# A change to a kernel

A Trainium2 kernel in raw Bass. Each change is traced through the code before it is run; then its result is given, and at the end why.

## The inputs

From the reference program:

~~~python
kernel_name = 'mk_xattn_ffn_d4_seqx_r8_df6a52'
~~~

The reference program's inputs, by name, type and shape:

~~~text
x: float32 [8, 56, 256]
ctx_2048: float32 [8, 1500, 256]
itok_BxS_0_1023: int32 [8, 56]
mask_BxS2_bk0: bool [8, 1500]
mask_BxS2_ff1: float32 [8, 1500]
L0_xattn_W_kvc: float32 [256, 64]
L0_xattn_W_dq: float32 [256, 96]
L0_xattn_W_uq: float32 [96, 2048]
L0_xattn_W_qr: float32 [96, 1024]
L0_xattn_W_uk: float32 [64, 2048]
L0_xattn_W_kr: float32 [64, 64]
L0_xattn_W_uv: float32 [64, 2048]
L0_xattn_W_o: float32 [2048, 256]
L0_ffn_W1: float32 [1024, 256]
L0_ffn_W2: float32 [256, 1024]
L1_ffn_gate_w: float32 [16, 256]
L1_ffn_expert_gate_up: float32 [16, 352, 256]
L1_ffn_expert_down: float32 [16, 256, 176]
L1_ffn_shared_gate_up: float32 [1408, 256]
L1_ffn_shared_down: float32 [256, 704]
L1_ffn_shared_gate_vec: float32 [1, 256]
L2_xattn_Wq: float32 [256, 256]
L2_xattn_bq: float32 [256]
L2_xattn_Wk: float32 [256, 256]
L2_xattn_bk: float32 [256]
L2_xattn_Wv: float32 [256, 256]
L2_xattn_bv: float32 [256]
L2_xattn_Wqf: float32 [64, 16]
L2_xattn_Wkf: float32 [64, 16]
L2_xattn_Wo: float32 [256, 256]
L2_xattn_bo: float32 [256]
L2_ffn_w_gate: float32 [704, 256]
L2_ffn_w_up: float32 [704, 256]
L2_ffn_w_down: float32 [256, 704]
L2_ffn_up_reorder_index: int32 [256]
L2_ffn_down_reorder_index: int32 [704]
L3_xattn_Wq: float32 [256, 2048]
L3_xattn_Wk: float32 [256, 2048]
L3_xattn_Wv: float32 [256, 2048]
L3_xattn_Wo: float32 [2048, 256]
L3_ffn_gate_w: float32 [256, 8]
L3_ffn_w_gate_up: float32 [8, 256, 1024]
L3_ffn_w_down: float32 [8, 512, 256]
L3_ffn_shared_gate_up: float32 [256, 1024]
L3_ffn_shared_down: float32 [512, 256]
~~~

## The kernel

This version passes the check below. Parts that the changes do not touch are left out, as marked.

~~~python
from contextlib import ExitStack
import numpy as np
import concourse.bass as bass
from concourse import mybir
F32 = mybir.dt.float32
BF16 = mybir.dt.bfloat16
I32 = mybir.dt.int32
U32 = mybir.dt.uint32
U8 = mybir.dt.uint8
ACT = mybir.ActivationFunctionType
ALU = mybir.AluOpType
AXIS = mybir.AxisListType
REDUCE = bass.bass_isa.ReduceOp
P = 128
B, S, D = 8, 56, 256
SP = 64
PAIRS = B // 2
T = B * SP
TOK = B * S
DC = D // P
LK = 1500
KT, KP = 12, 125
# ... lines 23 to 26 left out
DMA = 16
# ... lines 28 to 39 left out
class Core:
# ... lines 41 to 54 left out
        self.psum = ctx.enter_context(nc.psum_tensor("psum", [P, 8, 512], F32))
# ... lines 56 to 118 left out
    def ln_vector(self, dve, link, k):
# ... lines 120 to 128 left out
        for i in range(PAIRS):
            dve.tensor_scalar(self.xn_rows[:, i, :], self.x_rows[:, i, :], self.mean_var[:, i, 0:1],
                              self.rstd[:, i:i + 1], ALU.subtract, ALU.mult).then_inc(self.ln_rows, 1)
# ... lines 132 to 135 left out
    def keep_busy(self, pe, n, bank=5):
# ... lines 137 to 145 left out
    def ln_scalar(self, act, k):
        act.wait_ge(self.ln_turned, self.turn_of[k] + 1)
        for c in range(DC):
            act.copy(self.xn_cols[:, c, :], self.psum[:, c, :]).then_inc(self.ln_cols, 1)
# ... lines 150 to 152 left out
    return eng.bass.Fori(first, end, 1, engines=(eng.engine,), hint_back_edge=True)
# ... lines 154 to 157 left out
def store(core):
    dram = core.dram
    stored = core.sem("stored")
    with core.nc.Block(no_gpsimd_drain=True) as block:
        def write(eng, k):
            for b in range(k, B, 2):
                eng.dma_start(dram["out"][b], core.x_rows[k * SP:k * SP + S, b // 2, :]).then_inc(stored, DMA)
# ... lines 165 to 171 left out
H, HD = 16, 128
KVC, QC, R = 64, 96, 64
# ... lines 174 to 177 left out
HH = H // 2
ROW0 = GQ * HH
def window_attention(core):
    nc, dram, ps = core.nc, core.dram, core.psum
    k_ln = core.new_norm()
    dve0, Z = core.dve_n, AHEAD
    scale = 1.0 / float(np.sqrt(np.float32(HD + R)))
    ctx = ExitStack()
    with ctx:
# ... lines 187 to 189 left out
        w_kvc_t = sb("w_kvc_t", [KVC, D])
        w_kr2 = sb("w_kr2", [KVC, 2 * R])
        w_key = sb("w_key", [P, DC, P])
        w_key_sw = sb("w_key_sw", [P, DC, R])
# ... lines 194 to 196 left out
        w_abs = sb("w_abs", [QC, H * KVC])
# ... lines 198 to 200 left out
        q_lat = sb("q_lat", [QC, T])
# ... lines 202 to 230 left out
        lat = sb("lat", [P, HH, T])
# ... lines 232 to 237 left out
        fold_in = sem("w_fold_in")
# ... lines 239 to 250 left out
        comp_mm = sem("w_comp_mm")
        comp_ready = sem("w_comp_ready")
        q_mm = sem("w_q_mm")
        q_rot = sem("w_q_rot")
        q_abs = sem("w_q_abs")
        q_staged = sem("w_q_staged")
        score_mm = sem("w_score_mm")
# ... lines 258 to 268 left out
        def load_rows(eng, k):
            eng.wait_ge(zeroed, 1)
            for b in range(k, B, 2):
                eng.dma_start(core.x_rows[k * SP:k * SP + S, b // 2, :], dram["x"][b]).then_inc(x_loaded, DMA)
        @block.sync
        def _(sp):
            sp.dma_start(core.ident[:, :], dram["c_ident"]).then_inc(core.const_ready, DMA)
            load_rows(sp, 1)
            sp.dma_start(w_kvc_t[:, :], dram["w_kvc_t"]).then_inc(fold_in, DMA)
            sp.dma_start(w_kr2[:, :], dram["w_kr2"]).then_inc(fold_in, DMA)
            sp.dma_start(w_dq[:, :, :], dram["w_dq"]).then_inc(down_in, DMA)
            sp.dma_start(w_key[:, :, 0:KVC], dram["w_kvc"]).then_inc(fold_in, DMA)
# ... lines 281 to 288 left out
        def _(pool):
            pool.wait_ge(halves, 1)
            core.ln_pool(pool, k_ln)
            pool.sem_inc(q_staged, Z)
# ... lines 293 to 303 left out
            pool.wait_ge(q_abs, 1 + 2 * HH)
            for b in range(B):
                pool.wait_ge(score_mm, Z + b - 1)
                pool.tensor_copy(q_now[:, b % 2, :, :, :], q_cat[:, b * GROUPS:(b + 1) * GROUPS, :, :]) \
                    .then_inc(q_staged, 1)
                if b + 2 < B:
                    pool.wait_ge(got_turned, Z + b + 1)
                    gather(b + 2)
        @block.tensor
# ... lines 313 to 323 stand in the diff
            for h in range(H):
                ins = pe.matmul(ps[0:QC, 3 + h // 8, (h % 8) * KVC:(h % 8 + 1) * KVC],
                                w_uq_t[:, h, :], w_uk_t[:, h, :], start=True, stop=True)
            ins.then_inc(comp_mm, 1)
            pe.wait_ge(core.ln_cols, core.cols_ready(k_ln))
            pe.wait_ge(down_in, DMA)
            for c in range(DC):
# ... lines 331 to 339 stand in the diff
                    pe.wait_ge(q_rot, 2 * (j - 1))
                    pe.wait_ge(q_abs, 1 + 2 * (j - 1))
                bank = 3 * (j % 2)
                pe.matmul(packed(ps[:, bank, 0:TOK]), w_abs[:, j * P:(j + 1) * P], lq, start=True, stop=True)
# ... lines 344 to 346 left out
                ins.then_inc(q_mm, 1)
            def value_output(a):
                if a:
                    pe.wait_ge(comp_ready, 4)
                for j in range(4 * a, 4 * a + 4):
                    for k in range(2):
                        ins = pe.matmul(ps[k * KVC:(k + 1) * KVC, 6 + j // 2 % 2, (j % 2) * D:(j % 2 + 1) * D],
                                        w_uv_t[:, j + k * HH, :], w_o[:, j + k * HH, :], start=True, stop=True)
                ins.then_inc(comp_mm, 1)
# ... lines 356 to 386 left out
            def score(b):
# ... lines 388 to 390 left out
                pe.wait_ge(q_staged, Z + b + 1)
# ... lines 392 to 397 left out
                ins.then_inc(score_mm, 1)
# ... lines 399 to 425 left out
            pe.wait_ge(q_abs, 1 + 2 * HH)
# ... lines 427 to 430 left out
            pe.wait_ge(comp_ready, 5)
# ... lines 432 to 448 left out
        def _(act):
            load_rows(act, 0)
            for dst, src in ((w_uq_t, "w_uq_t"), (w_uk_t, "w_uk_t")):
# ... lines 452 to 467 stand in the diff
                    act.copy(q_cat[0:KVC, :, 2 * j + k, :],
                             ps[k * KVC:(k + 1) * KVC, 3 * (j % 2), 0:TOK]
                             .rearrange("p (n q) -> p n q", q=GQ)).then_inc(q_abs, 1)
            def value_output(a):
                act.wait_ge(comp_mm, 3 + a)
                act.copy(w_vo[:, 4 * a:4 * a + 4, :].rearrange("p j n -> p (j n)"),
                         ps[:, 6:8, :].rearrange("p a n -> p (a n)")).then_inc(comp_ready, 1)
            def turned_rows(b):
# ... lines 476 to 479 left out
                for c in range(2):
                    act.copy(got_t[:, c, :], ps[:, c, 0:gt]).then_inc(got_t_ready, 1)
            def latent_keys(b):
# ... lines 483 to 486 left out
                act.copy(keys[0:KVC, b % 2, :], ps[0:KVC, 3, 0:gt]).then_inc(key_latent, 1)
            def values(b):
# ... lines 489 to 492 left out
                act.copy(vals[:, b % 2, :, :],
                         ps[0:GR, 2, :].rearrange("p (g k) -> p g k", g=GROUPS)[:, :, 0:KVC]) \
# ... lines 495 to 504 left out
            def turned_probs(b):
                for k in range(2):
                    act.wait_ge(prob_turned, Z + 2 * b + k + 1)
                    act.wait_ge(lat_mm, Z + b)
                    act.copy(prob_t[:, k, :], ps[0:GR, k, 0:GROUPS * ROW0]).then_inc(prob_t_ready, 1)
# ... lines 510 to 524 left out
        def _(dve):
            link = InOrder(dve, core.dve_step, dve0)
            for x in (key_ready, score_sb, maxed, normed, lat_ready):
                dve.sem_inc(x, Z)
# ... lines 529 to 535 stand in the diff
            link(dve.tensor_scalar(row_f[:, :], seg_k[:, :], win_k[:, 0:1], 0.0, ALU.add, ALU.max))
            link(dve.tensor_scalar(row_c[:, :], row_f[:, :], float(LK - 1), None, ALU.min))
            dve.tensor_tensor(rows_at[:, :], row_c[:, :], seq_row[:, :], ALU.add).then_inc(rows_known, 1)
# ... lines 539 to 549 left out
            for j in range(HH):
                bank = 3 * (j % 2)
                dve.wait_ge(q_mm, 2 + j)
                link(dve.tensor_tensor(packed(rope_a[:, :]), packed(ps[:, bank + 1, 0:TOK]),
                                       rope_q[:, 0:1, :].to_broadcast([P, B, S]), ALU.mult))
                link(dve.tensor_tensor(packed(rope_b[:, :]), packed(ps[:, bank + 2, 0:TOK]),
                                       rope_q[:, 1:2, :].to_broadcast([P, B, S]), ALU.mult))
                for k in range(2):
                    r = slice(k * R, (k + 1) * R)
                    dve.tensor_tensor(q_cat[KVC:P, :, 2 * j + k, :],
                                      rope_a[r, :].rearrange("p (n q) -> p n q", q=GQ),
# ... lines 561 to 566 stand in the diff
                dve.wait_ge(got_turned, Z + b + 1)
                dve.wait_ge(key_ready, Z + b)
                dve.tensor_copy(got_t[:, 2, :], ps[:, 2, 0:gt]).then_inc(got_t_ready, 1)
            def rotary_keys(b):
# ... lines 571 to 574 left out
                link(dve.tensor_tensor(key_sin[KVC:P, :], ps[0:R, 4, 0:gt], got_t[0:R, 2, :], ALU.mult))
                dve.wait_ge(val_mm, Z + b - 1)
                dve.wait_ge(key_latent, Z + b + 1)
                link(dve.tensor_tensor(keys[KVC:P, b % 2, :], ps[KVC:P, 3, 0:gt], got_t[KVC:P, 2, :], ALU.mult))
                dve.tensor_tensor(keys[KVC:P, b % 2, :], keys[KVC:P, b % 2, :], key_sin[KVC:P, :], ALU.add) \
                    .then_inc(key_ready, 1)
            def scored(b):
                if b >= B:
                    return
                dve.wait_ge(score_mm, Z + b + 1)
# ... lines 585 to 629 left out
def lookup_ffn(core):
    nc, dram, ps = core.nc, core.dram, core.psum
    k_ln = core.new_norm()
    dve0 = core.dve_n
    ctx = ExitStack()
    with ctx:
# ... lines 636 to 674 left out
        def _(act):
            core.ln_scalar(act, k_ln)
# ... lines 677 to 681 left out
        def _(dve):
# ... lines 683 to 685 left out
            for f in range(FT0):
# ... lines 687 to 692 left out
                dve.tensor_scalar(t, t, ROUND, None, ALU.subtract).then_inc(rounded, 1)
# ... lines 694 to 699 left out
NH2, HD2, FD2 = 16, 16, 64
HP = NH2 // 2
VW = 2 * HD2
# ... lines 703 to 708 stand in the diff
F32R = mybir.dt.float32r
def split(x, y):
    (x_hi, x_lo), (y_hi, y_lo) = x, y
    return (x_hi, y_hi), (x_hi, y_lo), (x_lo, y_hi)
def memory_attention_and_features(core):
    nc, dram, ps = core.nc, core.dram, core.psum
    k_ln = core.new_norm()
    dve0, pool0, Z = core.dve_n, core.pool_n, AHEAD
    fp8 = core.fp8_weights
    ctx = ExitStack()
    with ctx:
# ... lines 720 to 724 left out
        ctx_r = sb("ctx_r", [KP, 2, KT, D])
# ... lines 726 to 770 left out
        def _(sp):
# ... lines 772 to 777 left out
            with sp.Fori(1, PAIRS) as n:
# ... lines 779 to 782 left out
                sp.wait_ge(score_mm, Z + n)
# ... lines 784 to 791 left out
        def _(pool):
            core.ln_pool(pool, k_ln)
            pool.sem_inc(q_staged, Z)
            pool.wait_ge(core.ln_cols, core.cols_ready(k_ln))
            link = InOrder(pool, core.pool_step, pool0)
            for n in range(PAIRS):
                pool.wait_ge(score_mm, Z + n)
                pool.tensor_copy(q_pair[:, :, :], core.xn_cols[:, :, n * P:(n + 1) * P]).then_inc(q_staged, 1)
# ... lines 800 to 805 left out
        def _(pe):
# ... lines 807 to 809 left out
            def scores(n):
                pe.wait_ge(q_staged, Z + n + 1)
# ... lines 812 to 814 left out
                if n:
                    pe.wait_ge(feat_act, Z + 2 * KT * 2 * n - 4)
                for m in range(3):
                    if n and m == 2:
                        pe.wait_ge(feat_act, Z + 2 * KT * 2 * n - 3)
# ... lines 820 to 824 left out
                ins.then_inc(score_mm, 1)
            def turn_probs(n):
                pe.wait_ge(exped, Z + n + 1)
                pe.wait_ge(feat_act, Z + 2 * KT * (2 * n + 1) - 4)
# ... lines 829 to 872 left out
            def features(b, u):
                if u == 0:
                    pe.wait_ge(k_lo_ready, Z + 6 * (b + 1))
                for x in range(2):
                    t = 2 * u + x
                    if u > 0:
                        pe.wait_ge(feat_act, Z + 2 * KT * b + 4 * u + 2 * x - 4)
# ... lines 880 to 892 left out
            def add_sums(b, u):
                if u == 0:
                    pe.wait_ge(sum_sb, Z + b)
                pe.wait_ge(feat_act, Z + 2 * KT * b + 4 * (u + 1))
# ... lines 897 to 904 left out
            def key_sums(b):
                pe.wait_ge(key_summed, Z + KT * (b + 1))
# ... lines 907 to 940 left out
        def _(act):
            for s in (exped, turned_sb, t_hi_ready, k_hi_ready, feat_act, sum_sb):
                act.sem_inc(s, Z)
            def split_context(b, n, k):
                act.wait_ge(v_mm, Z + ROUNDS * b)
                act.wait_ge(t_in[k], DMA * (n + 1))
                for c in range(DC):
                    act.copy(t_hi[:, c, :], ctx_t[:, k, c, :]).then_inc(t_hi_ready, 1)
# ... lines 949 to 951 left out
            for full, hi, _lo in w_splits:
                act.copy(hi, full).then_inc(w_hi_ready, 1)
# ... lines 954 to 962 left out
            def rounds(b):
                for u in range(ROUNDS):
                    act.wait_ge(sum_mm, Z + (ROUNDS + 1) * b + u - 1)
                    act.wait_ge(key_summed, Z + KT * b + 2 * (u - 1))
                    for x in range(2):
                        act.wait_ge(feat_mm, Z + KT * b + 2 * u + x + 1)
# ... lines 969 to 976 left out
            def keep_sums(b):
                act.wait_ge(sum_mm, Z + (ROUNDS + 1) * (b + 1))
                act.wait_ge(sum_turned, Z + b)
                act.copy(sums_sb[:, :], ps[:, 7, :]).then_inc(sum_sb, 1)
# ... lines 981 to 991 left out
        def _(dve):
# ... lines 993 to 998 left out
            def split_context(b, k):
                for c in range(DC):
                    dve.wait_ge(t_hi_ready, Z + DC * b + c + 1)
                    dve.tensor_tensor(t_lo[:, c, :], ctx_t[:, k, c, :], t_hi[:, c, :].bitcast(F32),
                                      ALU.subtract).then_inc(t_lo_ready, 1)
            split_context(0, 0)
            for y, (full, hi, lo) in enumerate(w_splits):
                dve.wait_ge(w_hi_ready, y + 1)
                dve.tensor_tensor(lo, full, hi.bitcast(F32), ALU.subtract).then_inc(w_lo_ready, 1)
            def mask_scores(n):
# ... lines 1009 to 1014 left out
                dve.wait_ge(score_mm, Z + n + 1)
# ... lines 1016 to 1032 left out
            def peaks(t):
                if t == 0:
                    dve.wait_ge(core.fp8_rows_in, DMA * 2 * FT2)
                    dve.wait_ge(core.fp8_down_in, DMA)
# ... lines 1037 to 1049 stand in the diff
                k = ps[:, 3, 2 * P:4 * P].rearrange("p (h w) -> p h w", w=QUAD)
                dst = kv_sums[:, b, :, :]
                lo, hi = slice(0, FD2), slice(FD2, P)
# ... lines 1053 to 1056 left out
            def sequence(b, each_tile=None):
                dve.wait_ge(v_sb, Z + ROUNDS * b)
                dve.wait_ge(key_summed, Z + KT * b)
                link(dve.tensor_copy(mask_now[:, :], mask2[:, b, :]))
                for e in range(6):
                    dve.wait_ge(k_hi_ready, Z + 6 * b + e + 1)
                    at = slice((e % 3) * KN, (e % 3 + 1) * KN)
                    dve.scalar_tensor_tensor(k_lo[:, e // 3, at], ps[:, 4 + e % 3, 0:KN],
                                             b_k[:, e // 3:e // 3 + 1], k_hi[:, e // 3, at].bitcast(F32),
                                             ALU.add, ALU.subtract).then_inc(k_lo_ready, 1)
                    if e == 2 and b % 2 == 0:
                        row_max()
                    if e == 2 and b:
                        keep_kv(b - 1)
                for u in range(ROUNDS):
                    t = 2 * u
                    dve.wait_ge(v_mm, Z + ROUNDS * b + u + 1)
                    dve.wait_ge(sum_mm, Z + (ROUNDS + 1) * b + u - 1)
                    dve.tensor_tensor(v_now[:, u % 2, :, :, :],
                                      ps[0:KP, 3, :].rearrange("p (x h e) -> p x h e", x=2, h=HP),
                                      mask_now[:, t:t + 2].unsqueeze(2).unsqueeze(3)
                                      .to_broadcast([KP, 2, HP, VW]), ALU.mult).then_inc(v_sb, 1)
                    for x in range(2):
                        dve.wait_ge(feat_act, Z + 2 * KT * b + 4 * u + 2 * x + 2)
                        if t + x == 0:
                            dve.wait_ge(sum_mm, Z + (ROUNDS + 1) * b)
                            dve.wait_ge(w_lo_ready, len(weights))
                            dve.tensor_scalar(feat_sum[:, :, :], feat[:, 0, 0, :, :], mask_now[:, 0:1], None,
                                              ALU.mult).then_inc(key_summed, 1)
                        else:
                            dve.wait_ge(key_summed, Z + KT * b + t + x)
                            dve.scalar_tensor_tensor(feat_sum[:, :, :], feat[:, u % 2, x, :, :],
                                                     mask_now[:, t + x:t + x + 1], feat_sum[:, :, :],
                                                     ALU.mult, ALU.add).then_inc(key_summed, 1)
                        if each_tile:
                            each_tile(t + x)
# ... lines 1093 to 1099 stand in the diff
                    add_out(n)
                elif n + 1 < PAIRS:
                    mask_scores(n + 1)
            keep_kv(B - 1)
            core.dve_n = link.n
def linear_attention(core):
    nc, dram, ps = core.nc, core.dram, core.psum
    k_ln = core.new_norm()
    dve0 = core.dve_n
    ctx = ExitStack()
    with ctx:
# ... lines 1111 to 1125 left out
        w_in, q_mm, q_sb, feat_mm, feat_sb, att_mm, divided, turned, turned_sb, out_mm = (sem("l_" + n) for n in (
# ... lines 1127 to 1141 left out
        def _(pe):
# ... lines 1143 to 1146 left out
            for g in range(2):
# ... lines 1148 to 1150 left out
                ins.then_inc(q_mm, 1)
# ... lines 1152 to 1182 left out
        def _(act):
            core.ln_scalar(act, k_ln)
            act.wait_ge(w_in, n_in)
            for g in range(2):
                act.wait_ge(q_mm, g + 1)
# ... lines 1188 to 1193 left out
            for c in range(DC):
                act.copy(vals_t[:, c, :], ps[:, 4 + c, :]).then_inc(turned_sb, 1)
# ... lines 1196 to 1225 left out
FT2 = -(-FF2 // P)
# ... lines 1227 to 1231 left out
FP8_TILES = 2 * FT2 + DC
# ... lines 1233 to 1235 left out
class Fp8Weights:
# ... lines 1237 to 1239 left out
        self.core = core
# ... lines 1241 to 1249 left out
        core = self.core
# ... lines 1251 to 1253 left out
        core = self.core
# ... lines 1255 to 1267 left out
    def find_scales(self, dve, link):
        fp8_scales(dve, link, self.peak[:, :], self.scale[:, :], self.inv[:, :])
    def find_exponents(self, dve, link, n):
        w, hi = self.tile(n)
        link(dve.tensor_scalar(w, w, self.inv[:, n:n + 1], None, ALU.mult))
        dve.tensor_scalar(hi.bitcast(U32), w.bitcast(U32), EXPONENT, None, ALU.bitwise_and) \
            .then_inc(self.core.fp8_exponents, 1)
    def round(self, pool, link, n):
        core = self.core
# ... lines 1277 to 1284 left out
        pool.tensor_tensor(w, w, unit, ALU.subtract).then_inc(core.fp8_rounded, 1)
def quantised_ffn(core):
    nc, dram, ps = core.nc, core.dram, core.psum
    k_ln = core.new_norm(turned=False)
    dve0, pool0 = core.dve_n, core.pool_n
    ctx = ExitStack()
    with ctx:
        def sb(name, shape, dt=F32):
            return ctx.enter_context(nc.sbuf_tensor("q_" + name, shape, dt))
        fp8 = core.fp8_weights
# ... lines 1295 to 1332 left out
        def _(pe):
            n = 0
            pe.wait_ge(core.fp8_rounded, FP8_TILES)
# ... lines 1336 to 1361 left out
            pe.wait_ge(w_cols_ready, 3 * FT2)
# ... lines 1363 to 1396 left out
        def _(act):
# ... lines 1398 to 1412 left out
            for c in range(DC):
                act.copy(xq_cols[:, c, :], ps[:, c, :]).then_inc(x_cols_ready, 1)
# ... lines 1415 to 1422 left out
            for i in range(PAIRS):
# ... lines 1424 to 1427 left out
                act.copy(hid_cols[:, i % 2, 4, :], ps[:, b + 1, 0:P]).then_inc(core.act_step, 1)
# ... lines 1429 to 1431 left out
        def _(dve):
# ... lines 1433 to 1435 left out
            def exponents(v, e):
                link(dve.tensor_scalar(e.bitcast(U32), v.bitcast(U32), EXPONENT, None, ALU.bitwise_and))
                link(dve.tensor_scalar(e, e, FP8_LEAST, FP8_ROUND, ALU.max, ALU.mult))
# ... lines 1439 to 1456 left out
            for i in range(PAIRS):
                dve.tensor_tensor(xq[:, i, :], xq[:, i, :], x_unit[:, i, :], ALU.subtract).then_inc(x_quant, 1)
# ... lines 1459 to 1472 left out
            for i in range(PAIRS):
# ... lines 1474 to 1477 left out
                dve.tensor_tensor(hid[:, i, :], hid[:, i, :], unit[:, :], ALU.subtract).then_inc(hid_quant, 1)
# ... lines 1479 to 1489 left out
RT = H * S // P
WS = 4
def full_attention(core):
    nc, dram, ps = core.nc, core.dram, core.psum
    k_ln = core.new_norm()
    dve0, Z = core.dve_n, AHEAD
    ctx = ExitStack()
    with ctx:
# ... lines 1498 to 1503 left out
        q_tile = sb("q_tile", [P, 2, DC, P])
        q_hi = sb("q_hi", [P, 2, DC, P], F32R)
        q_lo = sb("q_lo", [P, 2, DC, P], F32R)
# ... lines 1507 to 1541 left out
        turns = H // WS
        scale = 1.0 / float(np.sqrt(HD))
        raw_t = raw[:, 0:DC * LK].rearrange("p (c k) -> p c k", c=DC)
        raw_r = raw[0:KP, :].rearrange("p (t d) -> p t d", t=KT)
        def query_tile(i, x):
            return q_all[:, :, bass.ds(2 * i + x // RT, 1), x % RT * P:(x % RT + 1) * P] \
                .rearrange("p c b n -> p c (b n)")
        block = ctx.enter_context(nc.Block(no_gpsimd_drain=True))
        @block.sync
        def _(sp):
# ... lines 1552 to 1562 left out
                weights(s, s)
            context_turned(0)
            def next_weights(i):
# ... lines 1566 to 1574 stand in the diff
            sp.wait_ge(w_lo_ready, Z + H)
            for s in range(WS):
                weights(H + s, s)
            with sp.Fori(1, turns) as i:
                for s in range(WS):
                    sp.wait_ge(w_lo_ready, Z + H + (i - 1) * WS + s + 1)
                    weights((turns + i) * WS + s, s)
        @block.gpsimd
# ... lines 1583 to 1594 stand in the diff
                pe.sem_inc(x, Z)
            core.keep_busy(pe, 22)
            core.ln_tensor(pe, k_ln)
# ... lines 1598 to 1607 left out
            def fold(n, s):
                pe.wait_ge(head_lo_ready, Z + n + 1)
                pe.wait_ge(fold_sb, Z + n - 1)
# ... lines 1611 to 1619 left out
            with hinted_loop(pe, 1, turns) as i:
# ... lines 1621 to 1624 left out
            def score_part(n, turn, x, k, between=None):
                b = x // RT
                if k == 0:
                    pe.wait_ge(exped, Z + n - 1)
                    pe.wait_ge(q_lo_ready, Z + n + 1)
# ... lines 1630 to 1638 left out
                if k == 2:
                    ins.then_inc(score_mm, 1)
# ... lines 1641 to 1646 left out
            def mix_part(n, i, x, u):
# ... lines 1648 to 1650 left out
                if x % RT == 0:
                    pe.wait_ge(r_lo_ready, Z + 3 * (2 * i + x // RT) + u + 1)
# ... lines 1653 to 1657 left out
            def attention(i, first=False, last=False):
                for x in range(2 * RT):
                    n = i * 2 * RT + x
                    pe.wait_ge(exped, Z + n + 1)
                    for u in range(3):
# ... lines 1663 to 1675 left out
                        if x < 2 * RT - 2:
                            score_part(n + 2, i, x + 2, u, between=turn)
                        elif not last:
                            score_part(n + 2, i + 1, x + 2 - 2 * RT, u, between=turn)
                        elif turn:
                            turn()
                if last:
                    for u in range(3):
                        mix_part(n, i, x, u)
                    turn_mixed(n, x)
            for x in range(2):
                for k in range(3):
                    score_part(x, 0, x, k)
            attention(0, first=True)
            with hinted_loop(pe, 1, PAIRS - 1) as i:
                attention(i)
            attention(PAIRS - 1, last=True)
# ... lines 1693 to 1695 left out
            pe.wait_ge(mix_kept, Z + B * RT)
            def value(n, s):
                pe.wait_ge(w_lo_ready, Z + H + n + 1)
# ... lines 1699 to 1705 left out
            def output(n, s):
                pe.wait_ge(v_lo_ready, Z + n + 1)
                pe.wait_ge(w_lo_ready, Z + H + n + 1)
# ... lines 1709 to 1720 left out
            output(H - 1, WS - 1)
        @block.scalar
        def _(act):
            for x in (w_hi_ready, head_hi_ready, v_hi_ready, exped, q_hi_ready, t_hi_ready, r_hi_ready, p_hi_ready,
                      mix_kept):
                act.sem_inc(x, Z)
            def split_turned(b, s, c):
                act.wait_ge(raw_in, DMA * (2 * b + 1))
                act.wait_ge(score_mm, Z + RT * (b - 1))
                act.copy(t_hi[:, s, c, :], raw_t[:, c, :]).then_inc(t_hi_ready, 1)
            def split_rows(b, u):
                act.wait_ge(raw_in, DMA * (2 * b + 2))
                act.wait_ge(mix_mm, Z + 3 * (RT * b - 1) + u + 1)
                act.copy(r_hi[:, 4 * u:4 * u + 4, :], raw_r[:, 4 * u:4 * u + 4, :]).then_inc(r_hi_ready, 1)
            def split_weights(n, i, s):
                act.wait_ge(w_in[s], DMA * (i + 1))
                act.wait_ge(fold_mm, Z + n - WS + 1)
                act.copy(w_hi[:, s, :], w[:, s, :]).then_inc(w_hi_ready, 1)
            split_weights(0, 0, 0)
            act.wait_ge(core.ln_turned, core.turn_of[k_ln] + 1)
            for c in range(DC):
                act.copy(x_hi[:, c, :], ps[:, c, :]).then_inc(core.ln_cols, 1)
            def queries(n, s):
# ... lines 1744 to 1749 stand in the diff
                    if not (last and s + 2 >= WS):
                        split_weights(n + 2, i + (s + 2) // WS, (s + 2) % WS)
# ... lines 1752 to 1769 stand in the diff
                act.activation(prob[:, x % 2, :].rearrange("p (k n) -> p k n", k=3),
                               ps[:, 3 * (x % 2):3 * (x % 2) + 3, 0:KN], ACT.Exp,
                               bias=neg_max[:, x % 2:x % 2 + 1],
                               accum_out=sums[:, x % 2:x % 2 + 1]).then_inc(exped, 1)
            def keep_mixed(i, x, n):
                act.wait_ge(mix_turned, Z + n + 1)
                act.copy(query_tile(i, x), ps[:, 7, D:2 * D].rearrange("p (c n) -> p c n", c=DC)) \
                    .then_inc(mix_kept, 1)
            def attention(i, first=False, last=False):
                for x in range(2 * RT):
                    n = i * 2 * RT + x
                    b, r = x // RT, x % RT
                    for u in range(3):
                        act.wait_ge(turned, Z + 3 * n + u + 1)
                        act.wait_ge(mix_mm, Z + 3 * n + u - 2)
                        act.copy(p_hi[:, 4 * u:4 * u + 4, :].rearrange("p t n -> p (t n)"),
# ... lines 1786 to 1788 left out
                        if u == 0 and not (last and x == 2 * RT - 1):
                            exp(n + 1, x + 1)
                        if u == 1 and not (last and x + 3 >= 2 * RT):
                            split_queries(n + 3, x + 3)
                        if r == 0 and not (first and x == 0):
                            split_rows(2 * i + b, u)
                    if r in (2, 3) and not (last and b == 1):
# ... lines 1796 to 1803 stand in the diff
            with hinted_loop(act, 1, PAIRS - 1) as i:
                attention(i)
            attention(PAIRS - 1, last=True)
            def split_outputs(n):
                s = n % WS
                act.wait_ge(w_in[s], DMA * (turns + n // WS + 1))
                act.wait_ge(out_mm, Z + n - WS + 1)
                act.copy(w_hi[:, s, :], w[:, s, :]).then_inc(w_hi_ready, 1)
                act.wait_ge(mix_kept, Z + B * RT)
                act.wait_ge(v_mm, Z + n - 1)
                act.copy(mixed_hi[:, s % 2, :, :].rearrange("p c (b q) -> p c b q", b=B),
                         q_all[:, :, :, n * S:(n + 1) * S]).then_inc(mixed_hi_ready, 1)
            for n in range(2):
                split_outputs(n)
            for n in range(H):
                act.wait_ge(v_mm, Z + n + 1)
                act.wait_ge(out_mm, Z + n - 1)
                act.copy(unpad(head_hi[:, n % 2, :]), packed(ps[:, 2 + n % 2, 0:TOK])).then_inc(v_hi_ready, 1)
                if n + 2 < H:
                    split_outputs(n + 2)
        @block.vector
        def _(dve):
            link = InOrder(dve, core.dve_step, dve0)
            for x in (x_lo_ready, w_lo_ready, head_lo_ready, v_lo_ready, fold_sb, maxed, q_lo_ready, t_lo_ready,
# ... lines 1828 to 1830 left out
            def split_weights(n, s):
                dve.wait_ge(w_hi_ready, Z + n + 1)
                dve.tensor_tensor(w_lo[:, s, :], w[:, s, :], w_hi[:, s, :].bitcast(F32),
                                  ALU.subtract).then_inc(w_lo_ready, 1)
            def queries(n, s):
                dve.wait_ge(head_hi_ready, Z + n + 1)
                dve.tensor_tensor(head_lo[:, s % 2, 0:TOK], ps[:, 2 + s % 2, 0:TOK],
                                  head_hi[:, s % 2, 0:TOK].bitcast(F32), ALU.subtract).then_inc(head_lo_ready, 1)
# ... lines 1839 to 1842 left out
            for c in range(DC):
                dve.wait_ge(core.ln_cols, core.cols_ready(k_ln) - DC + c + 1)
                dve.tensor_tensor(x_lo[:, c, :], ps[:, c, :], x_hi[:, c, :].bitcast(F32),
                                  ALU.subtract).then_inc(x_lo_ready, 1)
            split_weights(1, 1)
            def split_turned(b, s, c):
                dve.wait_ge(t_hi_ready, Z + 2 * b + c + 1)
                dve.tensor_tensor(t_lo[:, s, c, :], raw_t[:, c, :], t_hi[:, s, c, :].bitcast(F32),
                                  ALU.subtract).then_inc(t_lo_ready, 1)
            def split_rows(b, u):
                dve.wait_ge(r_hi_ready, Z + 3 * b + u + 1)
                dve.tensor_tensor(r_lo[:, 4 * u:4 * u + 4, :], raw_r[:, 4 * u:4 * u + 4, :],
                                  r_hi[:, 4 * u:4 * u + 4, :].bitcast(F32), ALU.subtract).then_inc(r_lo_ready, 1)
            def folded(n, s):
                dve.wait_ge(fold_mm, Z + n + 1)
                for c in range(DC):
# ... lines 1859 to 1864 stand in the diff
                    queries(n, s)
                    if not (first and s == 0):
                        folded(n - 1, (s - 1) % WS)
                    if not (last and s + 2 >= WS):
# ... lines 1869 to 1885 stand in the diff
                dve.tensor_reduce(neg_max[:, x % 2:x % 2 + 1], ps[:, 3 * (x % 2):3 * (x % 2) + 3, 0:KN],
                                  AXIS.XY, ALU.max, negate=True).then_inc(maxed, 1)
# ... lines 1888 to 1891 left out
            def attention(i, first=False, last=False):
                for x in range(2 * RT):
                    n = i * 2 * RT + x
                    b, r = x // RT, x % RT
# ... lines 1896 to 1898 left out
                    if not (last and x == 2 * RT - 1):
                        row_max(n + 1, x + 1)
                    for u in range(3):
# ... lines 1902 to 1905 left out
                        dve.tensor_tensor(p_lo[:, p4, :].rearrange("p t n -> p (t n)"), ps[0:KP, 6, :],
                                          p_hi[:, p4, :].rearrange("p t n -> p (t n)").bitcast(F32),
                                          ALU.subtract).then_inc(p_lo_ready, 1)
                        if u == 1 and not (last and x + 3 >= 2 * RT):
                            split_queries(n + 3, x + 3)
                        if r == 0 and u < 2 and not (first and x == 0):
                            split_rows(2 * i + b, u)
                        if r == 1 and u == 0 and not (first and x == 1):
                            split_rows(2 * i + b, 2)
                        if r in (3, 4) and u == 0 and not (last and b == 1):
# ... lines 1916 to 1923 stand in the diff
            attention(0, first=True)
            with hinted_loop(dve, 1, PAIRS - 1) as i:
                link.loop(i, before, 2 * RT)
                attention(i)
            link.end(before, 2 * RT, PAIRS - 1)
            attention(PAIRS - 1, last=True)
            def split_outputs(n):
                s = n % WS
                dve.wait_ge(w_hi_ready, Z + H + n + 1)
                dve.tensor_tensor(w_lo[:, s, :], w[:, s, :], w_hi[:, s, :].bitcast(F32),
                                  ALU.subtract).then_inc(w_lo_ready, 1)
                dve.wait_ge(mixed_hi_ready, n + 1)
                dve.tensor_tensor(mixed_lo[:, s % 2, :, :].rearrange("p c (b q) -> p c b q", b=B),
                                  q_all[:, :, :, n * S:(n + 1) * S],
                                  mixed_hi[:, s % 2, :, :].rearrange("p c (b q) -> p c b q", b=B).bitcast(F32),
                                  ALU.subtract).then_inc(mixed_lo_ready, 1)
            for n in range(2):
                split_outputs(n)
            for n in range(H):
                dve.wait_ge(v_hi_ready, Z + n + 1)
                dve.tensor_tensor(unpad(head_lo[:, n % 2, :]), packed(ps[:, 2 + n % 2, 0:TOK]),
                                  unpad(head_hi[:, n % 2, :]).bitcast(F32), ALU.subtract) \
                    .then_inc(v_lo_ready, 1)
                if n + 2 < H:
                    split_outputs(n + 2)
            for a, done in enumerate((half_mm, out_mm)):
                dve.wait_ge(done, (Z if a else 0) + H)
# ... lines 1951 to 1955 left out
SLOTS = 4
LO_ROW = 32
def moe(core, tag, experts, top_k, tiles, shared_gate, per_owner, more_stages):
    nc, dram, ps = core.nc, core.dram, core.psum
    k_ln = core.new_norm()
# ... lines 1961 to 1964 left out
    with ctx:
# ... lines 1966 to 1969 left out
        before = sb("before", [P, experts, experts])
# ... lines 1971 to 2003 left out
        turns = tiles // SLOTS
# ... lines 2005 to 2083 left out
        def _(act):
            core.ln_scalar(act, k_ln)
            for c in range(DC):
                act.wait_ge(core.ln_cols, core.cols_ready(k_ln) - DC + c + 1)
                act.copy(x_hi[:, c, :], core.xn_cols[:, c, :]).then_inc(x_hi_ready, 1)
            def split_weights(n, i, s):
# ... lines 2090 to 2092 left out
                act.copy(w_hi[:, s, :], w[:, s, :]).then_inc(w_hi_ready, 1)
# ... lines 2094 to 2105 left out
            def hidden(n, s, first=False):
# ... lines 2107 to 2109 left out
                act.copy(hid_hi[:, s % 2, :], hid[:, s % 2, :]).then_inc(hid_hi_ready, 1)
# ... lines 2111 to 2115 left out
            act.copy(comb[0:ne, :], ps[0:ne, 7, :]).then_inc(comb_hi_ready, 1)
# ... lines 2117 to 2133 left out
        def _(dve):
# ... lines 2135 to 2138 left out
            def split_weights(n, s):
                dve.wait_ge(w_hi_ready, n + 1)
                dve.tensor_tensor(w_lo[:, s, :], w[:, s, 0:4 * P + D], w_hi[:, s, 0:4 * P + D].bitcast(F32),
                                  ALU.subtract).then_inc(w_lo_ready, 1)
# ... lines 2143 to 2146 left out
            for c in range(DC):
                dve.wait_ge(x_hi_ready, c + 1)
                dve.tensor_tensor(x_lo[:, c, :], core.xn_cols[:, c, :], x_hi[:, c, :].bitcast(F32),
                                  ALU.subtract).then_inc(x_lo_ready, 1)
# ... lines 2151 to 2155 left out
            dve.tensor_tensor(prob[:, :, :], logit[:, :, 0:experts],
                              top[:, :].unsqueeze(2).to_broadcast([P, PAIRS, experts]),
                              ALU.subtract).then_inc(maxed, 1)
# ... lines 2159 to 2186 left out
            dve.tensor_tensor(comb[LO_ROW:LO_ROW + ne, :], ps[0:ne, 7, :], comb[0:ne, :].bitcast(F32),
                              ALU.subtract).then_inc(comb_lo_ready, 1)
            def gated(n, i, s, more=True, early=False):
# ... lines 2190 to 2198 left out
                dve.tensor_tensor(hid_lo[:, s % 2, :], hid[:, s % 2, :], hid_hi[:, s % 2, :].bitcast(F32),
                                  ALU.subtract).then_inc(hid_lo_ready, 1)
# ... lines 2201 to 2319 left out
        core = Core(nc, ctx, dram)
# ... lines 2321 to 2330 left out
        for stage in STAGES_B:
# ... lines 2332 to 2350 left out
~~~

## The check

Each version is built for the chip and then run in the instruction-level simulator with its race detector on. The run must end, and the outputs must be finite and agree with the reference within bounds. A version can fail by a data race, a semaphore race, a deadlock, NaN or inf, wrong values, a read of memory that it has not written, or a refusal by the build. The simulator fills memory that was never written with NaN and refuses most reads of bytes that still belong to an earlier tile. The race detector takes semaphore waits and drains, with what follows from them, as order. Queue order serves between TensorE's matmuls and transposes, except in the row-tile case below; on another engine it does not order a compute instruction's write after an earlier compute instruction's read, whatever the distance. It also counts as data races, when nothing orders them, two engines on one PSUM bank and 32-partition quadrant, reads included; two matmuls from different row tiles of one tiling mode into one bank and quadrant; and two Pool instructions in which different Q7 cores both read or both write the same 16 partitions, the cores being counted from each operand's start partition. A wait on an engine's compute instruction covers its earlier compute instructions. Most reads of SBUF or PSUM bytes last written under another tensor's name are refused, padding included.

## Change 1, to the kernel above

~~~diff
--- before.py
+++ after.py
@@ -313,11 +313,6 @@
         def _(pe):
             for x in (got_turned, key_mm, val_mm, score_mm, prob_turned, lat_mm):
                 pe.sem_inc(x, Z)
-            pe.wait_ge(fold_in, DMA * 3)
-            for c in range(DC):
-                ins = pe.matmul(ps[:, 2, c * P:(c + 1) * P], w_kvc_t[:, c * P:(c + 1) * P], w_kr2[:, :],
-                                start=True, stop=True)
-            ins.then_inc(comp_mm, 1)
             pe.wait_ge(core.const_ready, DMA)
             core.ln_tensor(pe, k_ln)
             pe.wait_ge(absorb_in, DMA * 2)
@@ -331,9 +326,14 @@
                 ins = pe.matmul(ps[0:QC, 7, :], w_dq[:, c, :], core.xn_cols[:, c, :],
                                 start=(c == 0), stop=(c == DC - 1))
             ins.then_inc(q_mm, 1)
+            pe.wait_ge(fold_in, DMA * 3)
+            for c in range(DC):
+                ins = pe.matmul(ps[:, 2, c * P:(c + 1) * P], w_kvc_t[:, c * P:(c + 1) * P], w_kr2[:, :],
+                                start=True, stop=True)
+            ins.then_inc(comp_mm, 1)
             pe.wait_ge(query_in, DMA * 2)
             pe.wait_ge(q_abs, 1)
-            pe.wait_ge(comp_ready, 3)
+            pe.wait_ge(comp_ready, 1)
             lq = unpad(q_lat[:, :])
             for j in range(HH):
                 if j >= 2:
@@ -452,16 +452,16 @@
                 act.dma_start(dst[:, :, :], dram[src]).then_inc(absorb_in, DMA)
             for x in (got_t_ready, key_latent, val_ready, exped, prob_t_ready):
                 act.sem_inc(x, Z)
+            core.ln_scalar(act, k_ln)
             act.wait_ge(comp_mm, 1)
+            act.copy(w_abs[:, :], ps[0:QC, 3:5, :].rearrange("p a n -> p (a n)")).then_inc(comp_ready, 1)
+            act.wait_ge(q_mm, 1)
+            act.copy(q_lat[:, :], ps[0:QC, 7, :]).then_inc(q_abs, 1)
+            act.wait_ge(comp_mm, 2)
             act.copy(w_key[:, :, KVC:P], ps[:, 2, 0:2 * P].rearrange("p (c k) -> p c k", c=2)[:, :, 0:R]) \
                 .then_inc(comp_ready, 1)
             act.copy(w_key_sw[:, :, :], ps[:, 2, 0:2 * P].rearrange("p (c k) -> p c k", c=2)[:, :, R:P]) \
                 .then_inc(comp_ready, 1)
-            core.ln_scalar(act, k_ln)
-            act.wait_ge(comp_mm, 2)
-            act.copy(w_abs[:, :], ps[0:QC, 3:5, :].rearrange("p a n -> p (a n)")).then_inc(comp_ready, 1)
-            act.wait_ge(q_mm, 1)
-            act.copy(q_lat[:, :], ps[0:QC, 7, :]).then_inc(q_abs, 1)
             for j in range(HH):
                 act.wait_ge(q_mm, 2 + j)
                 for k in range(2):
@@ -529,7 +529,6 @@
             dve.memset(core.x_rows[:, :, :], 0.0).then_inc(zeroed, 1)
             dve.memset(core.minus_half[:, :], -0.5).then_inc(halves, 1)
             link(dve.memset(core.idle[:, :], 0.0))
-            link(dve.memset(lat[:, :, :], 0.0))
             dve.wait_ge(x_loaded, DMA * B)
             core.ln_vector(dve, link, k_ln)
             dve.wait_ge(idx_in, DMA * 6)
@@ -561,6 +560,7 @@
                                       rope_b[r, :].rearrange("p (n q) -> p n q", q=GQ), ALU.add) \
                         .then_inc(q_rot, 1)
                     dve.wait_ge(q_rot, 2 * j + k + 1)
+            link(dve.memset(lat[:, :, :], 0.0))
             def turned_table(b):
                 if b >= B:
                     return
@@ -703,6 +703,7 @@
 QUAD = 32
 ROUNDS = KT // 2
 FBANKS = (0, 1, 2, 4, 5, 6)
+EXPONENTS = 5
 BW = 2 * HD2 + 2
 FG = 512
 FH = FG // 2
@@ -1037,13 +1038,14 @@
                 fp8.find_peak(dve, link, t)
                 if t >= KT - DC:
                     fp8.find_peak(dve, link, t + DC)
-            def exponents(t):
-                if t == 0:
-                    fp8.find_scales(dve, link)
-                fp8.find_exponents(dve, link, t)
-                if t == KT - 1:
-                    for n in range(2 * FT2, FP8_TILES):
+            def exponents(first):
+                def at_tile(t):
+                    n = first + t // 2
+                    if n == 0 and t == 0:
+                        fp8.find_scales(dve, link)
+                    if t % 2 == 0 and t // 2 < EXPONENTS and n < FP8_TILES:
                         fp8.find_exponents(dve, link, n)
+                return at_tile
             def keep_kv(b):
                 dve.wait_ge(sum_turned, Z + b + 1)
                 kv = ps[:, 3, 0:2 * P].rearrange("p (h w) -> p h w", w=QUAD)
@@ -1093,7 +1095,8 @@
             mask_scores(0)
             for b in range(B):
                 n, second = b // 2, b % 2
-                sequence(b, each_tile={B - 4: peaks, B - 3: exponents}.get(b))
+                sequence(b, each_tile={B - 4: peaks, B - 3: exponents(0), B - 2: exponents(EXPONENTS),
+                                        B - 1: exponents(2 * EXPONENTS)}.get(b))
                 if b + 1 < B:
                     split_context(b + 1, (b + 1) % 2)
                 if not second:
@@ -1566,9 +1569,10 @@
                 for s in range(WS):
                     sp.wait_ge(w_lo_ready, Z + (i - 1) * WS + s + 1)
                     weights(i * WS + s, s)
-            with sp.Fori(1, turns) as i:
+            with sp.Fori(1, turns - 1) as i:
                 next_weights(i)
             context_rows(0)
+            next_weights(turns - 1)
             with sp.Fori(1, B) as b:
                 context_turned(b)
                 context_rows(b)
@@ -1583,12 +1587,18 @@
         def _(pool):
             core.ln_pool(pool, k_ln)
             pool.sem_inc(q_staged, Z)
+            def stage(i, x):
+                pool.wait_ge(q_lo_ready, Z + i * 2 * RT + x - 1)
+                pool.tensor_copy(q_tile[:, x % 2, :, :], query_tile(i, x)).then_inc(q_staged, 1)
+            for x in range(2):
+                pool.wait_ge(fold_sb, Z + (x + 1) * P // S + 1)
+                stage(0, x)
             pool.wait_ge(fold_sb, Z + H)
-            with pool.Fori(0, PAIRS) as i:
+            for x in range(2, 2 * RT):
+                stage(0, x)
+            with pool.Fori(1, PAIRS) as i:
                 for x in range(2 * RT):
-                    n = i * 2 * RT + x
-                    pool.wait_ge(q_lo_ready, Z + n - 1)
-                    pool.tensor_copy(q_tile[:, x % 2, :, :], query_tile(i, x)).then_inc(q_staged, 1)
+                    stage(i, x)
         @block.tensor
         def _(pe):
             for x in (head_mm, fold_mm, score_mm, turned, mix_mm, mix_turned, v_mm, out_mm):
@@ -1744,6 +1754,10 @@
                 act.wait_ge(head_mm, Z + n + 1)
                 act.wait_ge(fold_mm, Z + n - 1)
                 act.copy(head_hi[:, s % 2, 0:TOK], ps[:, 2 + s % 2, 0:TOK]).then_inc(head_hi_ready, 1)
+            def split_queries(n, x):
+                act.wait_ge(q_staged, Z + n + 1)
+                act.wait_ge(score_mm, Z + n - 1)
+                act.copy(q_hi[:, x % 2, :, :], q_tile[:, x % 2, :, :]).then_inc(q_hi_ready, 1)
             def turn(i, first=False, last=False):
                 for s in range(WS):
                     n = i * WS + s
@@ -1752,18 +1766,14 @@
                     queries(n, s)
                     if first and s < DC:
                         split_turned(0, 0, s)
-                    if last and s < 3:
-                        split_rows(0, s)
+                    if last and s < 2:
+                        split_queries(s, s)
             split_weights(1, 0, 1)
             act.wait_ge(cleared, 2)
             turn(0, first=True)
             with hinted_loop(act, 1, turns - 1) as i:
                 turn(i)
             turn(turns - 1, last=True)
-            def split_queries(n, x):
-                act.wait_ge(q_staged, Z + n + 1)
-                act.wait_ge(score_mm, Z + n - 1)
-                act.copy(q_hi[:, x % 2, :, :], q_tile[:, x % 2, :, :]).then_inc(q_hi_ready, 1)
             def exp(n, x):
                 act.wait_ge(maxed, Z + n + 1)
                 act.wait_ge(turned, Z + 3 * (n - 1))
@@ -1796,8 +1806,8 @@
                         split_turned(2 * i + b + 1, 1 - b, r - 2)
                 if last:
                     keep_mixed(i, x, n)
-            for x in range(2):
-                split_queries(x, x)
+            for u in range(3):
+                split_rows(0, u)
             exp(0, 0)
             split_queries(2, 2)
             attention(0, first=True)
@@ -1859,6 +1869,10 @@
                     ins = dve.tensor_scalar(q_all[:, c, :, bass.ds(n * S, S)],
                                             packed(ps[:, 4 + 2 * (s % 2) + c, 0:TOK]), scale, None, ALU.mult)
                 ins.then_inc(fold_sb, 1)
+            def split_queries(n, x):
+                dve.wait_ge(q_hi_ready, Z + n + 1)
+                dve.tensor_tensor(q_lo[:, x % 2, :, :], q_tile[:, x % 2, :, :], q_hi[:, x % 2, :, :].bitcast(F32),
+                                  ALU.subtract).then_inc(q_lo_ready, 1)
             def turn(i, first=False, last=False):
                 for s in range(WS):
                     n = i * WS + s
@@ -1869,17 +1883,13 @@
                         split_weights(n + 2, (s + 2) % WS)
                     if first and s < DC:
                         split_turned(0, 0, s)
-                    if last and s < 3:
-                        split_rows(0, s)
+                    if last and s < 2:
+                        split_queries(s, s)
             turn(0, first=True)
             with hinted_loop(dve, 1, turns - 1) as i:
                 turn(i)
             turn(turns - 1, last=True)
             folded(H - 1, WS - 1)
-            def split_queries(n, x):
-                dve.wait_ge(q_hi_ready, Z + n + 1)
-                dve.tensor_tensor(q_lo[:, x % 2, :, :], q_tile[:, x % 2, :, :], q_hi[:, x % 2, :, :].bitcast(F32),
-                                  ALU.subtract).then_inc(q_lo_ready, 1)
             def row_max(n, x):
                 dve.wait_ge(score_mm, Z + n + 1)
                 dve.wait_ge(exped, Z + n - 1)
@@ -1916,8 +1926,8 @@
                             split_turned(2 * i + b + 1, 1 - b, r - 3)
                 if last:
                     keep(n, x)
-            for x in range(2):
-                split_queries(x, x)
+            for u in range(3):
+                split_rows(0, u)
             row_max(0, 0)
             split_queries(2, 2)
             before = link.n
~~~

### Trace

1. The hunks in order.
- Window PE, first part: the fold matmuls (`w_kvc_t` × `w_kr2` into bank 2, then `comp_mm`) leave the head of the queue, with `fold_in` ≥ 3·16.
- Window PE, second part: they return after the `w_dq` matmuls. The wait before the query loop drops from `comp_ready` 3 to 1.
- Window ACT: order becomes `ln_scalar`, `w_abs` (`comp_mm` 1), `q_lat` (`q_mm` 1), then `w_key` and `w_key_sw` (`comp_mm` 2).
- Window DVE: the memset of `lat` moves after the rotary query loop.
- Memory attention DVE: `EXPONENTS = 5`; exponent work spreads over three sequences.
- Full attention SP: the last `next_weights` goes after `context_rows(0)`.
- Full attention Pool: two query tiles are staged early; the loop splits into a static part and a Fori from 1.
- Full attention ACT and DVE: `split_queries(0..1)` moves into the last turn, `split_rows(0, 0..2)` after it.

2. `comp_mm` counting. PE now increments it first after the absorb matmuls (banks 3 and 4), second after the fold (bank 2). ACT's `wait_ge(comp_mm, 1)` before `w_abs` and `wait_ge(comp_mm, 2)` before `w_key` match that order. `value_output` expects 3 + a, as before. The counts agree.

3. Could the moved fold deadlock? PE reaches it after `ln_cols` and `down_in`. It waits on three DMAs issued by SP; SP's printed loads of `w_kvc_t`, `w_kr2` and `w_kvc` need nothing from PE. ACT's `ln_scalar` needs `ln_turned`, which `core.ln_tensor` gives without the fold. No cycle arises there.

4. Who gates the reuse of bank 2? In the earlier version `comp_ready` 1 and 2 are the two copies out of bank 2, and 3 is `w_abs`, so PE's wait for 3 covered all. Now `comp_ready` 1 is `w_abs`, and 2 and 3 are `w_key` and `w_key_sw`. PE waits for 1 only. Is bank 2 written before the two copies end?

5. First trip of the query loop, j = 0. `bank = 3 * (j % 2)` is 0. The printed matmul writes bank 0. Lines 344 to 346 are left out, but DVE, after `wait_ge(q_mm, 2 + j)` = 2, reads `ps[:, bank + 1, 0:TOK]` and `ps[:, bank + 2, 0:TOK]`, which are banks 1 and 2. Those rotary products must therefore be written by TensorE before `ins.then_inc(q_mm, 1)`. Thus bank 2, columns 0 to 447, all four quadrants, is rewritten on trip 0.

6. Waits in front of that write: `query_in` (a DMA), `q_abs` ≥ 1 and `comp_ready` ≥ 1. The `if j >= 2` waits do not apply. `q_abs` 1 is the increment on the `q_lat` copy. On ACT's queue that copy stands before `act.wait_ge(comp_mm, 2)` and both bank 2 copies. A wait on it covers only what precedes it. `comp_ready` 1 stands on the still earlier `w_abs` copy. So nothing in these waits includes `w_key` or `w_key_sw`.

7. Is there an order from the other side? ACT starts the `w_key` copy when `comp_mm` reaches 2, that is when PE's fold ends. PE may by then already have `q_abs` 1 and `comp_ready` 1, since ACT finished both before it waited. PE goes straight on to trip 0, and ACT to `ps[:, 2, 0:2 * P]`. The fold and ACT's reads are ordered; ACT's reads and PE's next bank 2 write are not. `q_mm` is no help: it goes from PE outward. The columns overlap too, 0 to 255 against 0 to 447.

8. Could the left-out lines hold the missing wait? They sit between the `w_abs` matmul and the `q_mm` increment, and must hold two rotary products; in the earlier code `comp_ready` 3 already closed this hazard before the loop. Among PE's waits the printed change lowers only that one. Bank 2 on trip 0 is the same bank that the fold filled, and with that wait lowered the pair is unordered. The Trainium skill's PSUM page says engines meeting on one bank and 32-partition quadrant collide, and the hardware does not arbitrate; ACT could also copy rotary numbers into `w_key`.

9. Trip j = 1 uses banks 3, 4 and 5. Banks 3 and 4 hold the absorb result, read by the `w_abs` copy, and `comp_ready` 1 covers precisely that. Bank 7 holds the query latent, released by `q_abs` 1. At j = 2 PE waits `q_rot` 2 and `q_abs` 3; the latter follows the bank 2 copies on ACT's queue, but that is two trips too late.

10. The memset of `lat`: is it late for a reader? Printed lines show no use of `lat` before the attention part, and DVE links the memset before `turned_table`. Its later users are left out, but nothing printed reads it earlier.

11. Exponents. `at_tile` fires at t = 0, 2, 4, 6, 8, so n = first + 0..4. The three sequences give 0–4, 5–9 and 10–14, cut by `n < FP8_TILES`. `peaks` over t = 0..11, with `t + DC` for the last two, names tiles 0 to 13, so 14 tiles are covered. `find_scales` runs once at n = 0, one sequence after the peaks. Nothing is skipped or repeated.

12. Full attention staging. `stage(0, 0)` needs columns 0–127 of batch 0; it waits for `fold_sb` Z + 128//56 + 1 = Z + 3, covering 168 columns. `stage(0, 1)` waits Z + 5, covering 280 of the needed 256. Later folds write other columns. `stage(0, 2)` reuses slot 0 and waits `q_lo_ready` Z + 1. RT = 16·56/128 = 7, so the static part ends at x = 13, and the Fori continues at n = 14. The bounds close.

13. Last-turn `split_queries(s, s)`, s = 0 and 1: ACT waits `q_staged` Z + 1 and Z + 2, already reachable by head 5. DVE follows on `q_hi_ready`. `split_rows(0, u)` then runs on both engines before `exp(0, 0)` and `row_max(0, 0)`, in matching order. SP loads turns 1 and 2, then the context rows, then turn 3; that transfer's own waits are left out, while turn 3 waits on `w_lo_ready` of turn 2. No printed cycle appears.

14. Weighing. The full attention and exponent parts close on printed waits. The lowered `comp_ready` wait leaves PE's trip 0 write of bank 2 unordered with ACT's two reads of that bank. It stands in the first attention stage and a race detector based on waits sees it on any schedule. Wrong values would be only a consequence. The forecast is a data race on PSUM bank 2.

Verdict before the run: it fails with a data race (chance of passing: 4 in 100).

### Result

The version failed with a data race.

~~~text
PsumBankConflict: PSUM bank conflict (core 0): PE WRITE(psum) and the earlier Activation READ(psum) both use PSUM bank 2, partitions 0-31, and nothing orders them: the earlier instruction is Activation instruction #12 and engine PE is only synchronized with Activation instructions through #10.
Prior Instruction I-803 : ACT TensorCopy out=[dt.float32@w_key_sw_set:[[128, 128], [1, 128]]] in=[dt.float32@psum_set+1088:[[4096, 128], [128, 2], [1, 64]]]  update:S[w_comp_ready]++1
Current Instruction I-249 :  PE Matmult out=[dt.float32@psum_set+1024:[[4096, 128], [1, 448]]] in=[dt.float32@q_lat_set:[[512, 96], [64, 8], [1, 56]], dt.float32@w_qr_set+1024:[[2048, 96], [1, 128]]] start_tensor_calc=True stop_tensor_calc=True tile_size=(128, 128) tile_position=(0, 0)  update:S[w_q_mm]++1
~~~

## Trying a fix

Steps 4 to 7 found this: I-249 writes bank 2 in columns 0 to 447, I-803 is the unordered `w_key_sw` copy. PE's `comp_ready` 1 stops at `w_abs`. The repair must cover both later copies, hence a count of 3; no other printed `comp_ready` wait was lowered.

~~~diff
--- before.py
+++ after.py
@@ -334,5 +334,5 @@
             pe.wait_ge(query_in, DMA * 2)
             pe.wait_ge(q_abs, 1)
-            pe.wait_ge(comp_ready, 1)
+            pe.wait_ge(comp_ready, 3)
             lq = unpad(q_lat[:, :])
             for j in range(HH):
~~~

The third increment stands on the `w_key_sw` copy, so PE's write of bank 2 follows both reads. ACT needs only `comp_mm` 2 and earlier counts for it, all given before PE waits, so no cycle arises. The moved fold and the new order on ACT stay. What remains is a fault in a later stage that the first one hid, likeliest around the spread exponents or the early query staging, where some lines are left out. Chance of passing: 85 in 100.

The patched version failed with a data race.

~~~text
PsumBankConflict: PSUM bank conflict (core 0): PE WRITE(psum) and the earlier DVE READ(psum) both use PSUM bank 4, partitions 0-31, and nothing orders them: the earlier instruction is DVE instruction #858 and engine PE is only synchronized with DVE instructions through #857. Two engines may not access one 2048-byte PSUM bank within the same 32-partition quadrant at the same time, reads included and whether or not their bytes overlap (here partitions 0-127 on DVE and 0-127 on PE): the bank is one single-ported RAM per partition and the hardware does not arbitrate. On trn2 the NEFF runs to completion and NRT reports TRAINIUM_NC_ERROR_TYPE_PSUM_COLLISION (NRT_EXEC_COMPLETED_WITH_ERR, code 1004), a colliding read can return corrupted data and a colliding Activation or DVE write is mostly dropped; measured for every pairing of a PE write, an Activation read or write and a DVE read or write in one block, clean across quadrants and across banks. Order the two with a semaphore wait, or put them on different banks. (neuron-cc's scheduler fences such pairs, in a pass concourse does not run; Ti
~~~

### A second try, on top of the first

The bank 2 fault is gone; another that it hid now shows. The message is cut before any instruction is printed; #858 and #857 are DVE numbers. They fit full attention: in the last turn's s = 3, `queries(15, 3)` precedes `folded(14, 2)`, whose c = 0 copy reads bank 4. PE's fold of head 15 waits for `head_lo_ready` Z + 16, likely #857, and `fold_sb` only Z + 14. Score tile x = 1 likely writes banks 3 to 5, as `row_max` reads them. Its `q_lo_ready` Z + 2 used to follow every `folded`; the change moved `split_queries(1, 1)` to s = 1, ahead of head 14's copies. PE needs `fold_sb` Z + H - 1, which covers banks 4 and 5. Head 15's reads of banks 6 and 7 precede `row_max(0, 0)`, hence `exped`. Waiting on PE keeps the early split.

~~~diff
--- before.py
+++ after.py
@@ -1694,4 +1694,5 @@
                         mix_part(n, i, x, u)
                     turn_mixed(n, x)
+            pe.wait_ge(fold_sb, Z + H - 1)
             for x in range(2):
                 for k in range(3):
~~~

Z + 15 stands on head 14's last copy, after both of its reads, so the first scores in banks 3 to 5 follow them. DVE reaches that copy once PE has ended head 14's fold, which precedes the new wait, and the early query splits need only `fold_sb` Z + 5, so no cycle arises. Banks 2 and 3 are released by `head_lo_ready`. A further race in left-out attention lines remains possible but less likely than a pass. Chance of passing: 86 in 100.

The patched version passed the check.

The first message names the bank 2 pair in full. The second is cut before its instructions, so the bank 4 pair was inferred from the printed order, and the pass with the added wait bears it out. The patched version was not run on a chip. It cures both faults with more order than needed: `fold_sb` Z + 15 also holds tile x = 0, whose scores `row_max` reads from banks 0 to 2; a wait before x = 1 would be enough. The second try inferred the score banks from `row_max`, since the score matmuls are left out.

## Why change 1 failed

The deciding rule is the PSUM page's: a TensorE write and a ScalarE or VectorE read on one bank and quadrant must be ordered. By that page the chip raises an error and colliding reads return wrong data, so a chip run could be harmed (not run).

Before the change, `comp_ready` 3 protected bank 2. Banks 4 and 5 were protected by queue order on DVE: `split_queries` stood after `folded(H - 1, WS - 1)`.

The trace in hindsight. The forecast was right, by the real cause. Steps 5 to 7 decided it. The result settles step 8's doubt: no hidden wait lies between.

One sentence of step 14 is false: "The full attention and exponent parts close on printed waits". The second run reported an unordered DVE read and PE write on bank 4. With the third run's pass, this points to a missing wait in full attention, between `folded(14, 2)` and the scores of tile x = 1. Step 13 tested only for a cycle and did not ask which reads `q_lo_ready` had covered. The patched version adds that wait.

Steps 5, 8, 10 and 13 rested in part on left-out lines; the first message confirms step 5's write.

To carry over. When a PSUM producer and its evacuating copies move later and a semaphore threshold is lowered, list which copies the new count covers and compare them with every bank the next writer touches. When a consumer step moves ahead of other reads on its engine, recheck whichever later writes had relied on its semaphore to cover those reads.
